# Batched transformer layer with causal attention and shared plus routed feed-forward experts

A Trainium2 kernel in raw Bass, and a series of changes to it. Each change is traced through the code, then its result is given.

The kernel runs eight batches of 256 tokens through a layer of causal attention, normalization, a router and shared plus routed feed-forward units, with one hand-ordered instruction stream per engine. TensorE projects queries and keys, which are split into three bf16 parts, stored to `scratch` and reloaded as 96-row stacks in two alternating buffers, so that a single matmul sums six part products of a head. Score units, transposed scores and value projections share three PSUM banks named `ring`, while `ybank`, `misc` and `ff` hold most of the other results. Each iteration overlaps the attention of batch i with the projections of batch i + 1 and the feed-forward work of batches i - 1 and i - 2. Counting semaphores order everything between the engines and the DMA queues: every wait names the total that the awaited step must have reached.

## The inputs

The reference program's inputs, by name, type and shape:

~~~text
L0_attn_x: float32 [8, 256, 256]
L0_attn_Wq1: float32 [256, 256]
L0_attn_Wq2: float32 [256, 256]
L0_attn_Wk: float32 [256, 256]
L0_attn_Wv: float32 [256, 256]
L0_attn_Wlam: float32 [256, 16]
L0_attn_Wo: float32 [256, 256]
L0_ffn_router_weight: float32 [8, 256]
L0_ffn_sh_gate: float32 [1024, 256]
L0_ffn_sh_up: float32 [1024, 256]
L0_ffn_sh_down: float32 [256, 1024]
L0_ffn_r_gate: float32 [128, 256]
L0_ffn_r_up: float32 [128, 256]
L0_ffn_r_down: float32 [256, 128]
~~~

## The kernel

This version passes the check below. Parts that the changes do not touch are left out, as marked.

~~~python
from contextlib import ExitStack
import concourse.bass as bass
from concourse import mybir
P = 128
B, T, D = 8, 256, 256
HEADS = 16
HEAD_DIM = D // HEADS
QHEADS = 2 * HEADS
INTER, MOE_INTER, ROUTED = 1024, 128, 8
TT = T // P
DK = D // P
FF_UNITS = (INTER + MOE_INTER) // P
SHARED_UNITS = INTER // P
QK_BLOCKS = 3 * D // P
Q_BLOCKS = 2 * D // P
QK_JOBS = QK_BLOCKS // 2
Q_JOBS = Q_BLOCKS // 2
BLOCK_HEADS = P // HEAD_DIM
PROJ_COLS = 4 * D + HEADS
Q_PARTS = (0, 0, 0, 1, 1, 2)
K_PARTS = (0, 1, 2, 0, 1, 0)
SLOTS = len(Q_PARTS)
STACK_LOADS = 2 * SLOTS
STACK_ROWS = SLOTS * HEAD_DIM
MAX_PARTS = 2
GROUPS = 8
CONSTS = 6
ROUTER_STEPS = 5
LN_STEPS = 2 * TT
NORM1_STEPS = LN_STEPS
SCALE_STEPS = 4
SCALE_GROUP, SCALE_UNIT = 3, 2
LAST_STEPS = 3
V_COLS = 32
RING = 3
STACKS = 2
X_SLOTS = 3
REST_SLOTS = 2
HALF = P // 2
Q_TILES = T // HALF
KEY_BLOCKS = D // P
S_TILE_HEADS = (8, 4, 2, 2)
S_JOBS = tuple((i, j) for i, heads in enumerate(S_TILE_HEADS) for j in range(HEADS // heads))
S_UNITS = len(S_JOBS)
T_UNITS = 3 * GROUPS
DOWN_CHUNKS = 4
QK_AT = (3, 6, 10)
X1T_AT, ROUTER_AT, LOGIT_AT = 11, 15, 19
SHARED_AT, ROUTED_AT = (1, 5, 8, 12), 18
FF_FIRST, FF_MAX, FF_Y0, FF_Y1 = 0, range(1, 4), 7, 8
FF_SCORES = {1: 4, 3: 5, 5: 6}
PROJ_CHUNKS = QK_JOBS + 1
W_PROJ = PROJ_CHUNKS
W_OUT = W_PROJ + 1
W_ROUTER = W_OUT + 1
SCALE = float(HEAD_DIM) ** -0.5
NEG = -3.0e38
EPS = 1e-5
# ... lines 59 to 61 left out
ALU = mybir.AluOpType
ACT = mybir.ActivationFunctionType
AX_X = mybir.AxisListType.X
def build_layer(nc, x, xT, w_proj, w_out, w_gu, w_down, w_router, out):
    with ExitStack() as ctx:
        def sb(name, shape, dt=F32):
            return ctx.enter_context(nc.sbuf_tensor(name, shape, dt))
        def sem(name):
            return ctx.enter_context(nc.semaphore(name))
        scratch = nc.dram_tensor("qk_parts_dram", [3, HEAD_DIM, BLOCK_HEADS, QK_JOBS, 2 * T], BF16, kind="Internal").ap()
# ... lines 72 to 80 left out
        xt_hi, xt_lo = sb("xt_hi", [P, DK, T], F32R), sb("xt_lo", [P, DK, T], F32R)
        parts = sb("parts", [P, 3, QK_JOBS, 2 * T], BF16)
        rest = sb("rest", [P, REST_SLOTS, 2 * T])
        q_stacks = [sb(f"q_stack{k}", [P, BLOCK_HEADS, Q_JOBS, 2 * T], BF16) for k in range(STACKS)]
        k_stacks = [sb(f"k_stack{k}", [P, BLOCK_HEADS, KEY_BLOCKS, T], BF16) for k in range(STACKS)]
        v_ones = sb("v_ones", [P, TT, HEADS, V_COLS])
        lam_th = sb("lam_th", [P, TT, HEADS])
# ... lines 88 to 116 left out
        GU_PIECES = ((1, slice(0, gu_cols), prob_flat[:, DK * PROJ_COLS:DK * PROJ_COLS + gu_cols]),
                     (0, slice(0, yv_cols), yv[:, :, :].rearrange("p g t -> p (g t)")),
                     (0, slice(yv_cols, gu_cols), mlp_out[:, RING, 0:gu_cols - yv_cols]))
        DOWN_PIECES = ((slice(0, RING), mlp_out[:, 0:RING, :]), (slice(RING, 2 * RING), gate_t[:, :, :]),
                       (slice(2 * RING, FF_UNITS), h_full[:, :, :]))
        W_GATE_UP = len(GU_PIECES)
        W_DOWN = W_GATE_UP + len(DOWN_PIECES)
        def proj_chunk(c):
            return slice(c * 2 * P, (c + 1) * 2 * P if c < QK_JOBS else PROJ_COLS)
        ring = [ctx.enter_context(nc.psum_tensor(f"ring{k}", [P, 512], F32)) for k in range(RING)]
        ybank = [ctx.enter_context(nc.psum_tensor(f"ybank{k}", [P, 512], F32)) for k in range(2)]
        misc = ctx.enter_context(nc.psum_tensor("misc", [P, 512], F32))
        ff = [ctx.enter_context(nc.psum_tensor(f"ff{k}", [P, 512], F32)) for k in range(2)]
# ... lines 130 to 134 left out
        wd_loaded = [sem(f"wd{n}_loaded") for n in range(len(DOWN_PIECES))]
        parts_stored = [sem(f"parts{p}_stored") for p in range(3)]
        stack_loaded, max_loaded, out_stored = sem("stack_loaded"), sem("max_loaded"), sem("out_stored")
        consts_made, const_step = sem("consts_made"), sem("const_step")
        w_hi_done, w_lo_done = sem("w_hi_done"), sem("w_lo_done")
# ... lines 140 to 158 left out
        ATTN_STEPS = 1 + 3 * TT + NORM1_STEPS
        def is_first(b):
            return b == 0
        def rest_slot(b, n):
            return rest[:, (b * QK_JOBS + n) % REST_SLOTS, :]
        def s_job(u):
            i, j = S_JOBS[u]
            heads = S_TILE_HEADS[i]
            return i, range(j * heads, (j + 1) * heads), (i + 1) * HALF
        def spot(column):
            return divmod(column, Q_JOBS)
        def psum_order(ap):
            return ap.rearrange("p (h i t) -> p h i t", h=2, i=Q_TILES)
        def part_order(p, n):
            view = "p (i h t) -> p h i t" if n < Q_JOBS else "p (h i t) -> p h i t"
            return parts[:, p, n, :].rearrange(view, h=2, i=Q_TILES)
        def qk_bank(b, n):
            return (ybank[0], ybank[1], misc if is_first(b) else ybank[0])[n]
        def load_part(queue, b, p):
            queue.wait_ge(parts_stored[p], (b + 1) * (16 * QK_JOBS))
            for s in range(SLOTS):
                rows = slice(s, STACK_ROWS, SLOTS)
                if Q_PARTS[s] == p:
                    queue.dma_start(q_stacks[b % STACKS][rows, :, :, :], scratch[p, :, :, 0:Q_JOBS, :]).then_inc(stack_loaded, 16)
                if K_PARTS[s] == p:
                    queue.dma_start(k_stacks[b % STACKS][rows, :, :, :].rearrange("p r h t -> p r (h t)"), scratch[p, :, :, Q_JOBS, :]).then_inc(stack_loaded, 16)
        block = ctx.enter_context(nc.Block())
        @block.sync
        def _(sp):
            def load_xt(b):
                if not is_first(b):
                    sp.wait_ge(xt_hi_done, b)
                    sp.wait_ge(xt_lo_done, b)
                sp.dma_start(xt_raw[:, :, :], xT[b].rearrange("(k p) t -> p k t", p=P)).then_inc(xt_loaded, 16)
            def store_part(b, n, p):
                sp.wait_ge((qk_h_done, qk_m_done, qk_l_done)[p], b * QK_JOBS + n + 1)
                sp.dma_start(scratch[p].rearrange("d r n t -> r d n t")[:, :, n, :], parts[:, p, n, :]).then_inc(parts_stored[p], 16)
            def store_parts(b, jobs):
                for n in jobs:
                    for p in range(3):
                        store_part(b, n, p)
            def load_stacks(b, parts):
                if b >= STACKS:
                    sp.wait_ge(t_full, (b - STACKS + 1) * T_UNITS)
                for p in parts:
                    load_part(sp, b, p)
            def load_max(b):
                for p, made in enumerate((max_h_done, max_l_done)):
                    sp.wait_ge(made, b + 1)
                    sp.dma_start(q_stacks[b % STACKS][STACK_ROWS + p:STACK_ROWS + p + 1, :, :, :], max_parts[:, p, :]).then_inc(max_loaded, 16)
            def load_x(b):
                if b >= X_SLOTS:
                    sp.wait_ge(out_stored, (b - X_SLOTS + 1) * 16)
                elif b > 0:
                    sp.wait_ge(w_lo_done, W_ROUTER)
                sp.dma_start(xz[b % X_SLOTS][:, :, :], x[b].rearrange("(t p) d -> p t d", p=P)).then_inc(x_loaded, 16)
            def store_out(b):
                sp.wait_ge(out_done, (b + 1) * TT)
                sp.dma_start(out[b].rearrange("(t p) d -> p t d", p=P), xz[b % X_SLOTS][:, :, :]).then_inc(out_stored, 16)
            def iteration(i, has_next=True, has_last=True):
                load_x(i)
                if has_next:
                    store_parts(i + 1, range(QK_JOBS))
                if i + 2 < B:
                    load_xt(i + 2)
                load_max(i)
                if has_next:
                    load_stacks(i + 1, range(3))
                if is_first(i):
                    for n, (units, raw) in enumerate(DOWN_PIECES):
                        sp.dma_start(raw, w_down.rearrange("(n p) d -> p n d", p=P)[:, units, :]).then_inc(wd_loaded[n], 16)
                if has_last:
                    store_out(i - 2)
            load_xt(0)
            for c in range(PROJ_CHUNKS):
                cols = proj_chunk(c)
                sp.dma_start(wp_raw[:, :, cols], w_proj[:, cols].rearrange("(k p) n -> p k n", p=P)).then_inc(wp_loaded[c], 16)
            sp.dma_start(wo_raw, w_out.rearrange("(k p) n -> p k n", p=P)).then_inc(wo_loaded, 16)
            sp.wait_ge(consts_made, 1)
            sp.dma_start(wr_raw[:, :, 0:ROUTED], w_router.rearrange("(k p) n -> p k n", p=P)).then_inc(wr_loaded, 16)
            for n, (k, cols, raw) in enumerate(GU_PIECES):
                sp.dma_start(raw, w_gu[k * P:(k + 1) * P, cols]).then_inc(wg_loaded[n], 16)
            for n, p in ((0, 0), (1, 0), (0, 1), (2, 0), (1, 1), (2, 1), (0, 2), (1, 2), (2, 2)):
                store_part(0, n, p)
            load_stacks(0, range(1, 3))
            load_xt(1)
            for i in range(B):
                iteration(i, has_next=i + 1 < B, has_last=i >= 2)
            store_out(B - 2)
            for t in range(TT):
                sp.wait_ge(out_done, (B - 1) * TT + t + 1)
                sp.dma_start(out[B - 1, t * P:(t + 1) * P, :], xz[(B - 1) % X_SLOTS][:, t, :]).then_inc(out_stored, 16)
            sp.wait_ge(out_stored, 16 * (B - 1 + TT))
        @block.gpsimd
        def _(pool):
            pool.memset(xz[2][:, :, :], 0.0).then_inc(consts_made, 1)
            pool.wait_ge(consts_made, 1)
            for k_stack in k_stacks:
                pool.memset(k_stack[STACK_ROWS:STACK_ROWS + MAX_PARTS, :, :, :], 1.0).then_inc(const_step, 1)
            pool.wait_ge(const_step, STACKS)
            pool.memset(ident[:, :], 0.0).then_inc(const_step, 1)
            pool.memset(ident_b[:, :], 0.0).then_inc(const_step, 1)
            pool.memset(mask_b[:, :], 0.0).then_inc(const_step, 1)
            pool.memset(v_ones[:, :, :, HEAD_DIM:V_COLS], 0.0).then_inc(const_step, 1)
            pool.memset(minus_half[:, :], -0.5).then_inc(const_step, 1)
            pool.wait_ge(const_step, STACKS + 5)
            for m in (ident, ident_b):
                pool.affine_select(out=m[:, :], in_=m[:, :], compare_op=ALU.not_equal, fill=1.0, base=0,
# ... lines 267 to 274 left out
            def split_xt(b):
                pool.wait_ge(xt_hi_done, b + 1)
                pool.tensor_tensor(xt_lo[:, :, :], xt_raw[:, :, :], xt_hi[:, :, :].bitcast(F32), ALU.subtract).then_inc(xt_lo_done, 1)
# ... lines 278 to 282 left out
            def first_scale(b):
                base = b * SCALE_STEPS
                pool.wait_ge(attn_step, (b + 1) * ATTN_STEPS)
                if not is_first(b):
                    pool.wait_ge(x1_done, b * TT)
                pool.tensor_scalar(ln_t[:, 0, 0, :], ln_mv[:, 0, :, 1], 1.0, EPS, ALU.mult, ALU.add).then_inc(norm1_scale, 1)
# ... lines 289 to 293 left out
            def second_scale(b):
                pool.wait_ge(norm2_step, (b + 1) * LN_STEPS)
                if not is_first(b):
                    pool.wait_ge(out_done, b * TT)
                pool.tensor_scalar(ln_t[:, 1, 0, :], ln_mv[:, 1, :, 1], 1.0, EPS, ALU.mult, ALU.add).then_inc(norm2_scale, 1)
                pool.wait_ge(norm2_scale, 2 * b + 1)
                pool.tensor_tensor(ln_t[:, 1, 1, :], ln_t[:, 1, 0, :], minus_half[:, :], ALU.pow).then_inc(norm2_scale, 1)
            def third_part(b, n):
                if not is_first(b):
                    pool.wait_ge(parts_stored[2], b * (16 * QK_JOBS))
                pool.wait_ge(qk_m_done, b * QK_JOBS + n + 1)
                pool.tensor_tensor(part_order(2, n), psum_order(rest_slot(b, n)), part_order(1, n), ALU.subtract).then_inc(qk_l_done, 1)
            def split_weight(n, lo, raw, hi):
                pool.wait_ge(mlp_w_hi_done, n)
                pool.tensor_tensor(lo, raw, hi.bitcast(F32), ALU.subtract).then_inc(mlp_w_lo_done, 1)
# ... lines 309 to 330 left out
            def iteration(i, has_next, has_prev, has_last):
                if has_next:
                    split_xt(i + 1)
                if has_prev:
                    first_scale(i - 1)
                if has_next:
                    for n in range(QK_JOBS):
                        rest_part(i + 1, n)
                        third_part(i + 1, n)
                if has_last:
                    add_shared(i - 2)
                    add_routed(i - 2)
                if has_prev:
                    h_rests(i - 1, range(FF_MAX[-1]))
                causal(i, range(0, 1))
                if has_prev:
                    h_rests(i - 1, FF_MAX[-1:])
                for g in range(1, GROUPS):
                    causal(i, range(g, g + 1))
                    if has_last and g == SCALE_GROUP:
                        second_scale(i - 2)
                    if has_prev and g - 1 in FF_SCORES:
                        n = FF_SCORES[g - 1]
                        h_rests(i - 1, range(n, n + 1))
                if has_prev:
                    h_rests(i - 1, range(FF_Y0, FF_UNITS))
                if is_first(i):
                    for n, (units, raw) in enumerate(DOWN_PIECES):
                        split_weight(W_GATE_UP + n + 1, wd_lo[:, units, :], raw, wd_hi[:, units, :])
# ... lines 360 to 376 left out
        def _(act):
            def copy(o, i):
                return nc.scalar.activation(o, i, ACT.Copy)
            def split_xt(b):
                act.wait_ge(xt_loaded, (b + 1) * 16)
                copy(xt_hi[:, :, :], xt_raw[:, :, :]).then_inc(xt_hi_done, 1)
# ... lines 383 to 386 left out
            def first_part(b, n):
                act.wait_ge(qk_full, b * QK_JOBS + n + 1)
                if not is_first(b):
                    act.wait_ge(parts_stored[0], b * (16 * QK_JOBS))
                copy(part_order(0, n), psum_order(qk_bank(b, n)[:, :])).then_inc(qk_h_done, 1)
            def second_part(b, n):
                act.wait_ge(qk_rest_done, b * QK_JOBS + n + 1)
                if not is_first(b):
                    act.wait_ge(parts_stored[1], b * (16 * QK_JOBS))
                copy(part_order(1, n), psum_order(rest_slot(b, n))).then_inc(qk_m_done, 1)
            def values(b, t):
                act.wait_ge(v_full, b * TT + t + 1)
                copy(v_ones[:, t, :, 0:HEAD_DIM], ring[1 + t][:, 0:D].rearrange("p (h d) -> p h d", h=HEADS)).then_inc(v_copied, 1)
                act.activation(lam_th[:, t, :], ring[1 + t][:, D:D + HEADS], ACT.Tanh, scale=0.5).then_inc(v_done, 1)
# ... lines 401 to 418 left out
            def h_first(b, n):
                act.wait_ge(h_done, b * FF_UNITS + n + 1)
                copy(h_hi[:, n, :], h_full[:, n % RING, :]).then_inc(h_hi_done, 1)
# ... lines 422 to 444 left out
            def copy_shared(b):
                act.wait_ge(shared_full, b + 1)
                if not is_first(b):
                    act.wait_ge(z2_shared_done, b)
                copy(shared_out, ff[1][:, :].rearrange("p (t d) -> p t d", t=TT)).then_inc(shared_copied, 1)
            def scale_routed(b):
                act.wait_ge(routed_full, b + 1)
                act.wait_ge(router_step, (b + 1) * ROUTER_STEPS)
                if not is_first(b):
                    act.wait_ge(z2_done, b * TT)
                for t in range(TT):
                    act.activation(routed_out[:, t, :], ff[0][:, t * D:(t + 1) * D], ACT.Copy,
                                   scale=comb[:, 5, t:t + 1]).then_inc(routed_copied, 1)
            def iteration(i, has_next, has_prev, has_last):
                if has_next:
                    split_xt(i + 1)
                    raw_part(i + 1, 0)
                    first_part(i + 1, 0)
                    second_part(i + 1, 0)
                    raw_part(i + 1, 1)
                    first_part(i + 1, 1)
                if has_prev:
                    first_norm(i - 1)
                if has_next:
                    second_part(i + 1, 1)
                    raw_part(i + 1, 2)
                    first_part(i + 1, 2)
                if has_prev:
                    x1T_first(i - 1)
                if has_next:
                    second_part(i + 1, 2)
                if has_last:
                    copy_shared(i - 2)
                if has_prev:
                    router(i - 1)
                if has_last:
                    scale_routed(i - 2)
                if has_prev:
                    router_exp(i - 1)
                    mlp_units(i - 1, (FF_FIRST,))
                max_first(i)
                if has_prev:
                    mlp_units(i - 1, FF_MAX)
                if is_first(i):
                    act.wait_ge(mlp_w_lo_done, 1)
                exps(i, 0)
                if has_prev:
                    h_first(i - 1, FF_MAX[-1])
                for g in range(1, GROUPS):
                    exps(i, g)
                    if has_prev and g in FF_SCORES:
                        gate_tanh(i - 1, FF_SCORES[g])
                    if has_prev and g - 1 in FF_SCORES:
                        h_first(i - 1, FF_SCORES[g - 1])
                if is_first(i):
                    for n, (units, raw) in enumerate(DOWN_PIECES):
                        split_weight(wd_hi[:, units, :], raw, wd_loaded[n], mlp_w_hi_done)
                if has_prev:
                    gate_tanh(i - 1, FF_Y0)
                    gate_tanh(i - 1, FF_Y1)
                    h_first(i - 1, FF_Y0)
                if has_next:
                    values(i + 1, 0)
                yT_first(i)
                if has_prev:
                    h_first(i - 1, FF_Y1)
                if has_next:
                    values(i + 1, 1)
            def split_weight(hi, raw, loaded, done=w_hi_done):
                act.wait_ge(loaded, 16)
                copy(hi, raw).then_inc(done, 1)
            split_xt(0)
            for c in range(QK_JOBS):
                split_weight(wp_hi[:, :, proj_chunk(c)], wp_raw[:, :, proj_chunk(c)], wp_loaded[c])
                if c > 0:
                    first_part(0, c - 1)
            split_weight(wp_hi[:, :, proj_chunk(QK_JOBS)], wp_raw[:, :, proj_chunk(QK_JOBS)], wp_loaded[QK_JOBS])
            second_part(0, 0)
            first_part(0, QK_JOBS - 1)
            for n in range(1, QK_JOBS):
                second_part(0, n)
            act.wait_ge(consts_made, CONSTS)
            for t in range(TT):
                values(0, t)
            load_part(act, 0, 0)
            split_weight(wo_hi[:, :, :], wo_raw, wo_loaded)
            split_weight(wr_hi[:, :, :], wr_raw, wr_loaded)
            for n, (k, cols, raw) in enumerate(GU_PIECES):
                split_weight(wg_hi[:, k, cols], raw, wg_loaded[n], mlp_w_hi_done)
            for i in range(B):
                iteration(i, i + 1 < B, i >= 1, i >= 2)
            first_norm(B - 1)
            x1T_first(B - 1)
            router(B - 1, ybank[1])
            mlp_units(B - 1, range(1))
            router_exp(B - 1)
            mlp_units(B - 1, range(1, FF_UNITS))
            h_first(B - 1, FF_UNITS - 1)
        @block.tensor
        def _(pe):
# ... lines 545 to 548 left out
            def qk_job(b, n):
                if n == 0:
                    pe.wait_ge(xt_hi_done, b + 1)
                    pe.wait_ge(xt_lo_done, b + 1)
                if is_first(b):
                    pe.wait_ge(w_hi_done, n + 1)
                    pe.wait_ge(w_lo_done, n + 1)
                elif n == QK_JOBS - 1:
                    pe.wait_ge(qk_raw_done, (b - 1) * QK_JOBS + 1)
                    pe.wait_ge(qk_h_done, b * QK_JOBS + 1)
                elif b == 1:
                    pe.wait_ge(qk_h_done, n + 1)
                    pe.wait_ge(qk_rest_done, n + 1)
                elif n == 0:
                    pe.wait_ge(z1_done, b - 1)
                else:
                    pe.wait_ge(y2_done, (b - 1) * TT)
                for h in range(2):
                    f = slice((2 * n + h) * P, (2 * n + h + 1) * P)
                    for k in range(DK):
                        mm = product(qk_bank(b, n)[:, h * T:(h + 1) * T], wp_hi[:, k, f], wp_lo[:, k, f],
                                     xt_hi[:, k, :], xt_lo[:, k, :], k == 0, k == DK - 1)
                mm.then_inc(qk_full, 1)
            def v_job(b, t):
                q = slice(t * P, (t + 1) * P)
                w = slice(3 * D, PROJ_COLS)
                for k in range(DK):
                    mm = product(ring[1 + t][:, 0:D + HEADS], xt_hi[:, k, q], xt_lo[:, k, q], wp_hi[:, k, w], wp_lo[:, k, w],
                                 k == 0, k == DK - 1)
                mm.then_inc(v_full, 1)
            def keys_of(b, rows, n, tokens):
                block, row = divmod(n, BLOCK_HEADS)
                return k_stacks[b % STACKS][rows, row, block, tokens]
            def q_pair(b, rows, n, columns):
                block, row = divmod(n, BLOCK_HEADS)
                return q_stacks[b % STACKS][rows, row, block, columns]
            def s_unit(b, u):
                if u == 0:
                    if not is_first(b):
                        pe.wait_ge(exp_done, b * T_UNITS - RING + 1)
                elif u < RING:
                    pe.wait_ge(v_done, b * TT + u)
                else:
                    pe.wait_ge(max_done, b * S_UNITS + u - RING + 1)
                bank = ring[u % RING]
                i, columns, keys = s_job(u)
                o = bank[:, 0:len(columns) * keys].rearrange("p (h k) -> p h k", k=keys)
                pe.matmul(o[:, :, keys - HALF:keys], ident_b[:, :], mask_b[:, :].unsqueeze(1).to_broadcast([P, len(columns), HALF]),
                          start=True, stop=False, skip_group_check=True)
                rows = slice(0, STACK_ROWS)
                for j, c in enumerate(columns):
                    row, block = spot(c)
                    mm = pe.matmul(o[:, j, :], q_stacks[b % STACKS][rows, row, block, i * P:(i + 1) * P], k_stacks[b % STACKS][rows, row, block, 0:keys],
                                   start=False, stop=True, skip_group_check=True)
                mm.then_inc(s_full, 1)
            def max_job(b, has_prev):
                pe.wait_ge(max_done, b * S_UNITS + S_UNITS)
                if has_prev:
                    pe.wait_ge(x1T_lo_done, b)
                mm = pe.transpose(misc[0:HEADS * Q_TILES, 0:P], neg_max[:, :, :].rearrange("p c i -> p (c i)"), ident[:, :])
                mm.then_inc(maxT_full, 1)
            def t_group(b, g):
                rows = slice(0, STACK_ROWS + MAX_PARTS)
                for u in range(3):
                    if g == 0:
                        pe.wait_ge(max_done, b * S_UNITS + S_UNITS - RING + u + 1)
                    else:
                        pe.wait_ge(exp_done, b * T_UNITS + 3 * (g - 1) + u + 1)
                    if u < 2:
                        n = 2 * g + u
                        mm = pe.matmul(ring[u][:, :], keys_of(b, rows, n, slice(0, P)), q_pair(b, rows, n, slice(0, 2 * T)), start=True, stop=True)
                    else:
                        for j in range(2):
                            n = 2 * g + j
                            mm = pe.matmul(ring[u][:, j * T:(j + 1) * T], keys_of(b, rows, n, slice(P, T)), q_pair(b, rows, n, slice(T, 2 * T)),
                                           start=True, stop=True)
                    mm.then_inc(t_full, 1)
# ... lines 626 to 647 left out
            def y_jobs(b, t):
                for k, (done, full) in enumerate(((y1_done, y1_full), (y2_done, y2_full))):
                    if t == 0:
                        pe.wait_ge(yv_done, b * GROUPS + (k + 1) * (GROUPS // 2))
                        pe.wait_ge(yv_done, b * GROUPS + GROUPS - 1 + k)
                    else:
                        pe.wait_ge(done, b * TT + t)
                    for j in range(4):
                        mm = pe.transpose(ybank[k][:, j * P:(j + 1) * P], yv[:, 4 * k + j, t * P:(t + 1) * P], ident[:, :])
                    mm.then_inc(full, 1)
            def yT_job(b):
                pe.wait_ge(max_l_done, b + 1)
                for t in range(TT):
                    pe.wait_ge(y_done, b * TT + t + 1)
                    for k in range(DK):
                        mm = pe.transpose(misc[:, k * T + t * P:k * T + (t + 1) * P], y1[:, t, k * P:(k + 1) * P], ident[:, :])
                mm.then_inc(yT_full, 1)
            def wo_job(b):
                pe.wait_ge(yT_hi_done, b + 1)
                pe.wait_ge(yT_lo_done, b + 1)
                pe.wait_ge(y1_done, (b + 1) * TT)
                if is_first(b):
                    pe.wait_ge(w_hi_done, W_OUT)
                    pe.wait_ge(w_lo_done, W_OUT)
                for t in range(TT):
                    q = slice(t * P, (t + 1) * P)
                    for k in range(DK):
                        mm = product(ybank[0][:, t * D:(t + 1) * D], yT_hi[:, k, q], yT_lo[:, k, q], wo_hi[:, k, :], wo_lo[:, k, :],
                                     k == 0, k == DK - 1)
                mm.then_inc(wo_full, 1)
# ... lines 678 to 684 left out
            def gu_units(b, units, router_first=True):
                for n in units:
                    if n == 0:
                        pe.wait_ge(x1T_hi_done, b + 1)
                        pe.wait_ge(x1T_lo_done, b + 1)
                        if router_first:
                            if not is_first(b):
                                pe.wait_ge(routed_copied, b * TT)
                            pe.wait_ge(logitT_done, b + 1)
                    if n == 1:
                        if router_first:
                            pe.wait_ge(top_done, (b + 1) * TT)
                        else:
                            pe.wait_ge(z2_shared_done, b)
                    if n > 1:
# ... lines 700 to 702 left out
                    for j in range(2):
                        f = slice((2 * n + j) * P, (2 * n + j + 1) * P)
                        for k in range(DK):
                            mm = product(ff[n % 2][:, j * T:(j + 1) * T], wg_hi[:, k, f], wg_lo[:, k, f], x1T_hi[:, k, :], x1T_lo[:, k, :],
                                         k == 0, k == DK - 1)
                    mm.then_inc(gu_full, 1)
            def router_job(b, bank=ff[0]):
                pe.wait_ge(x1T_hi_done, b + 1)
                pe.wait_ge(x1T_lo_done, b + 1)
                if not is_first(b):
                    pe.wait_ge(h_done, b * FF_UNITS)
                else:
                    pe.wait_ge(w_hi_done, W_ROUTER)
                    pe.wait_ge(w_lo_done, W_ROUTER)
# ... lines 717 to 719 left out
            def logit_job(b, bank=ff[1]):
                if not is_first(b) and bank is ff[1]:
                    pe.wait_ge(shared_copied, b)
                pe.wait_ge(logitT_done, b + 1)
# ... lines 724 to 726 left out
            def down(bank, t, units, first, last):
                for n in units:
                    q = slice(t * P, (t + 1) * P)
                    mm = product(bank[:, t * D:(t + 1) * D], h_hi[:, n, q], h_lo[:, n, q], wd_hi[:, n, :], wd_lo[:, n, :],
                                 n == first, n == last)
                return mm
            def shared_chunk(b, c, bank=ff[1]):
                half = SHARED_UNITS * TT // DOWN_CHUNKS
                t, n = divmod(c * half, SHARED_UNITS)
                if t == 0:
                    pe.wait_ge(h_lo_done, b * FF_UNITS + n + half)
                mm = down(bank, t, range(n, n + half), 0, SHARED_UNITS - 1)
                if c == DOWN_CHUNKS - 1:
                    mm.then_inc(shared_full, 1)
            def routed_job(b, bank=ff[0]):
                if bank is ff[0]:
                    pe.wait_ge(logitT_done, b + 2)
                pe.wait_ge(h_lo_done, (b + 1) * FF_UNITS)
                for t in range(TT):
                    mm = down(bank, t, range(SHARED_UNITS, FF_UNITS), SHARED_UNITS, FF_UNITS - 1)
                mm.then_inc(routed_full, 1)
            def iteration(i, has_next, has_prev, has_last):
                if i == 2:
                    pe.wait_ge(mlp_w_lo_done, W_DOWN)
                pe.wait_ge(stack_loaded, (i + 1) * (16 * STACK_LOADS))
                for u in range(S_UNITS):
                    s_unit(i, u)
                    if has_next and u in QK_AT:
                        qk_job(i + 1, QK_AT.index(u))
                    if has_last and u in SHARED_AT:
                        shared_chunk(i - 2, SHARED_AT.index(u))
                    if has_prev and u == X1T_AT:
                        x1T_job(i - 1)
                    if has_prev and u == ROUTER_AT:
                        router_job(i - 1)
                    if has_last and u == ROUTED_AT:
                        routed_job(i - 2)
                    if has_prev and u == LOGIT_AT:
                        logit_job(i - 1)
                if has_prev:
                    gu_units(i - 1, (FF_FIRST,))
                max_job(i, has_prev)
                if has_prev:
                    gu_units(i - 1, FF_MAX)
                pe.wait_ge(max_loaded, (i + 1) * (16 * MAX_PARTS))
                for g in range(GROUPS + 2):
                    if g < GROUPS:
                        t_group(i, g)
                    if g in FF_SCORES and has_prev:
                        gu_units(i - 1, (FF_SCORES[g],))
                    if g >= 2:
                        pv_group(i, g - 2, has_next)
                y_jobs(i, 0)
                if has_prev:
                    gu_units(i - 1, (FF_Y0,))
                y_jobs(i, 1)
                if has_prev:
                    gu_units(i - 1, (FF_Y1,))
                if has_next:
                    v_job(i + 1, 0)
                yT_job(i)
                if has_next:
                    v_job(i + 1, 1)
                wo_job(i)
            for n in range(QK_JOBS):
                qk_job(0, n)
            pe.wait_ge(w_hi_done, W_PROJ)
            pe.wait_ge(w_lo_done, W_PROJ)
            for t in range(TT):
                v_job(0, t)
            pe.wait_ge(consts_made, CONSTS)
            for i in range(B):
                iteration(i, i + 1 < B, i >= 1, i >= 2)
            for c in range(DOWN_CHUNKS - 1):
                shared_chunk(B - 2, c)
            routed_job(B - 2, ring[1])
            x1T_job(B - 1)
            shared_chunk(B - 2, DOWN_CHUNKS - 1)
            router_job(B - 1, ybank[1])
# ... lines 806 to 816 left out
        def _(dve):
            def stepper(semaphore, done):
                count = [done]
                def step(ins):
                    count[0] = count[0] + 1
                    ins.then_inc(semaphore, 1)
                def settle():
                    dve.wait_ge(semaphore, count[0])
                return step, settle
            def norm_stats(which, z, step, settle):
                for t in range(TT):
                    step(dve.bn_stats(ln_stats[:, which, t, :], z[:, t, :]))
            def norm_mean(which, step, settle):
                settle()
                for t in range(TT):
                    step(dve.bn_aggr(ln_mv[:, which, t, :], ln_stats[:, which, t, :]))
# ... lines 833 to 835 left out
            def qk_rest(b, n):
# ... lines 837 to 839 left out
                dve.tensor_tensor(psum_order(rest_slot(b, n)), psum_order(qk_bank(b, n)[:, :]), part_order(0, n), ALU.subtract).then_inc(qk_rest_done, 1)
            def row_max(b, u):
                dve.wait_ge(s_full, b * S_UNITS + u + 1)
                i, columns, keys = s_job(u)
                dve.tensor_reduce(neg_max[:, columns.start:columns.stop, i], ring[u % RING][:, 0:len(columns) * keys].rearrange("p (h k) -> p h k", k=keys),
                                  AX_X, ALU.max,
                                  negate=True).then_inc(max_done, 1)
# ... lines 847 to 849 left out
            def mlp_unit(b, n):
                dve.wait_ge(gate_th_done, b * FF_UNITS + n + 1)
                dve.scalar_tensor_tensor(gate_t[:, n % RING, :], gate_t[:, n % RING, :], 1.0, ff[n % 2][:, 0:T], ALU.add,
                                         ALU.mult).then_inc(gate_done, 1)
                dve.wait_ge(gate_done, b * FF_UNITS + n + 1)
                if n >= RING:
                    dve.wait_ge(h_lo_done, b * FF_UNITS + n - RING + 1)
                dve.scalar_tensor_tensor(h_full[:, n % RING, :], gate_t[:, n % RING, :], 0.5, ff[n % 2][:, T:2 * T], ALU.mult,
                                         ALU.mult).then_inc(h_done, 1)
# ... lines 859 to 862 left out
                def heads(bank):
                    return bank[:, :].rearrange("p (h c) -> p h c", c=V_COLS)
                def wide(r):
                    return r.unsqueeze(2).to_broadcast([P, HEADS, HEAD_DIM])
# ... lines 867 to 882 left out
            def yT_second(b):
                dve.wait_ge(yT_hi_done, b + 1)
                dve.tensor_tensor(yT_lo[:, :, :], misc[:, :].rearrange("p (k t) -> p k t", k=DK), yT_hi[:, :, :].bitcast(F32),
                                  ALU.subtract).then_inc(yT_lo_done, 1)
            def add_input(b):
                dve.wait_ge(wo_full, b + 1)
                dve.wait_ge(x_loaded, (b + 1) * 16)
                z = xz[b % X_SLOTS]
                dve.tensor_tensor(z[:, :, :], ybank[0][:, :].rearrange("p (t d) -> p t d", t=TT), z[:, :, :], ALU.add).then_inc(z1_done, 1)
                dve.wait_ge(z1_done, b + 1)
            def x1T_second(b):
                dve.wait_ge(x1T_hi_done, b + 1)
                dve.tensor_tensor(x1T_lo[:, :, :], misc[:, :].rearrange("p (k t) -> p k t", k=DK), x1T_hi[:, :, :].bitcast(F32),
                                  ALU.subtract).then_inc(x1T_lo_done, 1)
# ... lines 897 to 923 left out
            def second_norm_start(b, step, settle):
                dve.wait_ge(z2_done, (b + 1) * TT)
                norm_stats(1, xz[b % X_SLOTS], step, settle)
                norm_mean(1, step, settle)
            def second_norm_end(b):
                dve.wait_ge(norm2_scale, 2 * (b + 1))
# ... lines 930 to 933 left out
            def last_tile(t, step, settle):
                z = xz[(B - 1) % X_SLOTS][:, t, :]
                one = slice(t, t + 1)
                dve.wait_ge(last_shared_full, t + 1)
                dve.tensor_tensor(z, last_shared[t][:, t * D:(t + 1) * D], z, ALU.add).then_inc(last_shared_added, 1)
                dve.wait_ge(last_routed_full, t + 1)
                dve.wait_ge(last_shared_added, t + 1)
                dve.wait_ge(router_step, B * ROUTER_STEPS)
                step(dve.scalar_tensor_tensor(z, last_routed[t][:, t * D:(t + 1) * D], comb[:, 5, one], z, ALU.mult, ALU.add))
                settle()
                step(dve.bn_stats(ln_stats[:, 1, t, :], z))
                settle()
                step(dve.bn_aggr(ln_mv[:, 1, t, :], ln_stats[:, 1, t, :]))
                dve.wait_ge(last_scale, 2 * (t + 1))
                dve.tensor_scalar(z, z, ln_mv[:, 1, t, 0:1], ln_t[:, 1, 1, one], ALU.subtract, ALU.mult).then_inc(out_done, 1)
            def iteration(i, has_prev, has_last):
                attn = stepper(attn_step, i * ATTN_STEPS)
                router_steps = stepper(router_step, (i - 1) * ROUTER_STEPS)
                norm2 = stepper(norm2_step, (i - 2) * LN_STEPS)
                if has_prev:
                    before = stepper(attn_step, i * ATTN_STEPS - NORM1_STEPS + TT)
                for u in range(S_UNITS):
                    row_max(i, u)
                    if has_prev:
                        if u == 0:
                            norm_mean(0, *before)
                        if u - 2 == X1T_AT:
                            x1T_second(i - 1)
                        if u - 1 == LOGIT_AT:
                            router_top(i - 1, router_steps[0])
                if has_prev:
                    mlp_unit(i - 1, FF_FIRST)
                max_second(i)
                attn[0](dve.tensor_scalar(lam[:, :, :], lam_th[:, :, :], 0.5, 0.5, ALU.mult, ALU.add))
                if has_prev:
                    for n in FF_MAX:
                        mlp_unit(i - 1, n)
                        if n == FF_MAX[0]:
                            router_sum(i - 1, *router_steps)
                for g in range(GROUPS):
                    if g == 0 and is_first(i):
                        dve.wait_ge(mlp_w_lo_done, W_GATE_UP)
                    if has_prev and g + 1 in FF_SCORES:
                        mlp_unit(i - 1, FF_SCORES[g + 1])
                    evacuate_pv(i, g)
                    if has_last:
                        if g == 0:
                            second_norm_start(i - 2, *norm2)
                        elif g == SCALE_GROUP + 2:
                            second_norm_end(i - 2)
                normalize_y(i, 0, *attn)
                if has_prev:
                    mlp_unit(i - 1, FF_Y0)
                normalize_y(i, 1, *attn)
                if has_prev:
                    mlp_unit(i - 1, FF_Y1)
                yT_second(i)
                add_input(i)
                norm_stats(0, xz[i % X_SLOTS], *attn)
            def split_weight(n, lo, raw, hi):
                dve.wait_ge(w_hi_done, n)
                dve.tensor_tensor(lo, raw, hi.bitcast(F32), ALU.subtract).then_inc(w_lo_done, 1)
            def split_mlp_weight(n, lo, raw, hi):
                dve.wait_ge(mlp_w_hi_done, n)
                dve.tensor_tensor(lo, raw, hi.bitcast(F32), ALU.subtract).then_inc(mlp_w_lo_done, 1)
            split_xt(0)
            for c in range(QK_JOBS):
                split_weight(c + 1, wp_lo[:, :, proj_chunk(c)], wp_raw[:, :, proj_chunk(c)], wp_hi[:, :, proj_chunk(c)])
                if c > 0:
                    qk_rest(0, c - 1)
            split_weight(W_PROJ, wp_lo[:, :, proj_chunk(QK_JOBS)], wp_raw[:, :, proj_chunk(QK_JOBS)], wp_hi[:, :, proj_chunk(QK_JOBS)])
            qk_rest(0, QK_JOBS - 1)
            split_weight(W_OUT, wo_lo[:, :, :], wo_raw, wo_hi[:, :, :])
# ... lines 1007 to 1011 left out
            first = stepper(attn_step, B * ATTN_STEPS - NORM1_STEPS + TT)
            norm_mean(0, *first)
            x1T_second(B - 1)
            add_shared(B - 2)
# ... lines 1016 to 1030 left out
_OUT = ((B, T, D), "float32")
def kernel(**inputs):
# ... lines 1033 to 1037 left out
    up = np.concatenate([a["ffn_sh_up"], a["ffn_r_up"]]).reshape(FF_UNITS, 1, P, D)
    q_cols = np.concatenate([a["attn_Wq1"], a["attn_Wq2"]], axis=1).reshape(D, Q_JOBS, BLOCK_HEADS, 2, HEAD_DIM)
    q_cols = q_cols.transpose(0, 1, 3, 2, 4).reshape(D, 2 * D)
    arrays = {
# ... lines 1042 to 1051 left out
    args = {n: nc.dram_tensor(n, v.shape, mybir.dt.from_np(v.dtype), kind="ExternalInput").ap() for n, v in arrays.items()}
    out = nc.dram_tensor("out", _OUT[0], F32, kind="ExternalOutput").ap()
# ... lines 1054 to 1056 left out
~~~

## The check

Each version is built for the chip and then run in the instruction-level simulator with its race detector on. The run must end, and the outputs must be finite and agree with the reference within bounds. A version can fail by a data race (a PSUM bank conflict among them), a semaphore race, a deadlock, NaN or inf, wrong values, a read of memory that it has not written, or a refusal by the build. The simulator fills memory that was never written with NaN and refuses most reads of bytes that still belong to an earlier tile.

## Change 1, to the kernel above

~~~diff
--- before.py
+++ after.py
@@ -174,14 +174,6 @@
             return parts[:, p, n, :].rearrange(view, h=2, i=Q_TILES)
         def qk_bank(b, n):
             return (ybank[0], ybank[1], misc if is_first(b) else ybank[0])[n]
-        def load_part(queue, b, p):
-            queue.wait_ge(parts_stored[p], (b + 1) * (16 * QK_JOBS))
-            for s in range(SLOTS):
-                rows = slice(s, STACK_ROWS, SLOTS)
-                if Q_PARTS[s] == p:
-                    queue.dma_start(q_stacks[b % STACKS][rows, :, :, :], scratch[p, :, :, 0:Q_JOBS, :]).then_inc(stack_loaded, 16)
-                if K_PARTS[s] == p:
-                    queue.dma_start(k_stacks[b % STACKS][rows, :, :, :].rearrange("p r h t -> p r (h t)"), scratch[p, :, :, Q_JOBS, :]).then_inc(stack_loaded, 16)
         block = ctx.enter_context(nc.Block())
         @block.sync
         def _(sp):
@@ -197,11 +189,17 @@
                 for n in jobs:
                     for p in range(3):
                         store_part(b, n, p)
-            def load_stacks(b, parts):
+            def load_stacks(b):
                 if b >= STACKS:
                     sp.wait_ge(t_full, (b - STACKS + 1) * T_UNITS)
-                for p in parts:
-                    load_part(sp, b, p)
+                for p in range(3):
+                    sp.wait_ge(parts_stored[p], (b + 1) * (16 * QK_JOBS))
+                    for s in range(SLOTS):
+                        rows = slice(s, STACK_ROWS, SLOTS)
+                        if Q_PARTS[s] == p:
+                            sp.dma_start(q_stacks[b % STACKS][rows, :, :, :], scratch[p, :, :, 0:Q_JOBS, :]).then_inc(stack_loaded, 16)
+                        if K_PARTS[s] == p:
+                            sp.dma_start(k_stacks[b % STACKS][rows, :, :, :].rearrange("p r h t -> p r (h t)"), scratch[p, :, :, Q_JOBS, :]).then_inc(stack_loaded, 16)
             def load_max(b):
                 for p, made in enumerate((max_h_done, max_l_done)):
                     sp.wait_ge(made, b + 1)
@@ -223,7 +221,7 @@
                     load_xt(i + 2)
                 load_max(i)
                 if has_next:
-                    load_stacks(i + 1, range(3))
+                    load_stacks(i + 1)
                 if is_first(i):
                     for n, (units, raw) in enumerate(DOWN_PIECES):
                         sp.dma_start(raw, w_down.rearrange("(n p) d -> p n d", p=P)[:, units, :]).then_inc(wd_loaded[n], 16)
@@ -240,8 +238,8 @@
                 sp.dma_start(raw, w_gu[k * P:(k + 1) * P, cols]).then_inc(wg_loaded[n], 16)
             for n, p in ((0, 0), (1, 0), (0, 1), (2, 0), (1, 1), (2, 1), (0, 2), (1, 2), (2, 2)):
                 store_part(0, n, p)
-            load_stacks(0, range(1, 3))
             load_xt(1)
+            load_stacks(0)
             for i in range(B):
                 iteration(i, has_next=i + 1 < B, has_last=i >= 2)
             store_out(B - 2)
@@ -526,7 +524,6 @@
             act.wait_ge(consts_made, CONSTS)
             for t in range(TT):
                 values(0, t)
-            load_part(act, 0, 0)
             split_weight(wo_hi[:, :, :], wo_raw, wo_loaded)
             split_weight(wr_hi[:, :, :], wr_raw, wr_loaded)
             for n, (k, cols, raw) in enumerate(GU_PIECES):
@@ -745,12 +742,17 @@
                 for t in range(TT):
                     mm = down(bank, t, range(SHARED_UNITS, FF_UNITS), SHARED_UNITS, FF_UNITS - 1)
                 mm.then_inc(routed_full, 1)
+            def first_scores(b):
+                pe.wait_ge(stack_loaded, (b + 1) * (16 * STACK_LOADS))
+                s_unit(b, 0)
             def iteration(i, has_next, has_prev, has_last):
                 if i == 2:
                     pe.wait_ge(mlp_w_lo_done, W_DOWN)
-                pe.wait_ge(stack_loaded, (i + 1) * (16 * STACK_LOADS))
+                if not has_prev:
+                    first_scores(i)
                 for u in range(S_UNITS):
-                    s_unit(i, u)
+                    if u > 0:
+                        s_unit(i, u)
                     if has_next and u in QK_AT:
                         qk_job(i + 1, QK_AT.index(u))
                     if has_last and u in SHARED_AT:
@@ -787,6 +789,7 @@
                 yT_job(i)
                 if has_next:
                     v_job(i + 1, 1)
+                    first_scores(i + 1)
                 wo_job(i)
             for n in range(QK_JOBS):
                 qk_job(0, n)
@@ -952,11 +955,13 @@
                 norm2 = stepper(norm2_step, (i - 2) * LN_STEPS)
                 if has_prev:
                     before = stepper(attn_step, i * ATTN_STEPS - NORM1_STEPS + TT)
-                for u in range(S_UNITS):
+                if not has_prev:
+                    row_max(i, 0)
+                else:
+                    norm_mean(0, *before)
+                for u in range(1, S_UNITS):
                     row_max(i, u)
                     if has_prev:
-                        if u == 0:
-                            norm_mean(0, *before)
                         if u - 2 == X1T_AT:
                             x1T_second(i - 1)
                         if u - 1 == LOGIT_AT:
@@ -988,6 +993,8 @@
                 if has_prev:
                     mlp_unit(i - 1, FF_Y1)
                 yT_second(i)
+                if i + 1 < B:
+                    row_max(i + 1, 0)
                 add_input(i)
                 norm_stats(0, xz[i % X_SLOTS], *attn)
             def split_weight(n, lo, raw, hi):
~~~

The change issues all of batch 0's stack loads on the sync queue after `load_xt(1)`, and moves each later batch's first score unit and its `row_max` into the end of the preceding iteration. Two things are to be checked: whether `first_scores(i + 1)` finds `ring[0]` released and `stack_loaded` reachable before `wo_job(i)`, and whether `row_max(i + 1, 0)` overwrites `neg_max` only after its last batch-`i` reader.

`s_unit(i + 1, 0)` waits for `exp_done` at `b * T_UNITS - RING + 1`, that is 24(i + 1) - 2, the count for batch i's unit 21, the last that `t_group` puts in `ring[0]`. `v_job` writes `ring[1 + t]`. `load_stacks(i + 1)` issues 12 DMAs of 16, the awaited 192 per batch. Ahead of it on the sync queue stand `load_x(i)`, `store_parts(i + 1, range(QK_JOBS))`, `load_xt(i + 2)` and `load_max(i)`. The projections and `max_job(i)` that feed them precede `first_scores(i + 1)` on TensorE, and none needs `wo_job(i)`. The bank is free and the count is reachable.

`max_job(i)` transposes `neg_max` before `first_scores(i + 1)` in TensorE's stream. `row_max(i + 1, 0)` waits for `s_full` at 22(i + 1) + 1, attached to that unit's last matmul. The Trainium skill's TensorE page says that matmuls, transposes included, complete in program order, so the read ends before VectorE writes. `load_max(i)` also awaits both halves of the maximum before the stacks load. `wo_job(i)` needs `yT_second(i)`, which stands ahead of `row_max(i + 1, 0)`, so no circle closes.

Verdict: it passes the check.

Result: the version passed the check.

## Change 2, to the kernel above

~~~diff
--- before.py
+++ after.py
@@ -526,7 +526,6 @@
             act.wait_ge(consts_made, CONSTS)
             for t in range(TT):
                 values(0, t)
-            load_part(act, 0, 0)
             split_weight(wo_hi[:, :, :], wo_raw, wo_loaded)
             split_weight(wr_hi[:, :, :], wr_raw, wr_loaded)
             for n, (k, cols, raw) in enumerate(GU_PIECES):
~~~

The change removes the call `load_part(act, 0, 0)` from the scalar engine's startup and leaves the sync queue's `load_stacks(0, range(1, 3))` as it was. Two things are to be checked: whether `stack_loaded` reaches `16 * STACK_LOADS` for the tensor engine's wait in iteration 0, and whether every row of `q_stacks[0]` and `k_stacks[0]` that `s_unit(0, u)` reads has been written.

`STACK_LOADS` is 12, so iteration 0 on TensorE opens with a wait for `stack_loaded` at 192. `load_stacks(0, range(1, 3))` issues four DMAs for part 1 (query slots 3 and 4, key slots 1 and 4) and two for part 2 (query slot 5, key slot 2). Six DMAs of 16 give 96. The next increments would come from `load_stacks(1, range(3))` in the sync queue's `iteration(0)`, behind `store_parts(1, range(QK_JOBS))`. Its first wait is `qk_h_done` at 4, while batch 0 supplies 3. The fourth comes from ScalarE's `first_part(1, 0)`, which waits for `qk_full` at 4. That count comes from `qk_job(1, 0)`, issued on TensorE after `s_unit(0, 3)`, behind the wait for 192. TensorE, ScalarE and the sync queue wait on one another in a circle.

`s_unit(0, u)` reads rows 0 to 95 of both stacks. Query slots 0, 1, 2 and key slots 0, 3, 5 have no load, which leaves 48 of 96 rows unwritten in each. That second fault is never reached, because the wait stands ahead of every such read.

Verdict: it deadlocks.

Result: the version deadlocked.

~~~text
DeadlockException: Deadlock detected!
simulate(): machine quiescent with 52 timeline(s) still parked — deadlock:
  core 0 I-1177: parked on SemWait { wait: SyncWait { sync_type: semaphore, id: 128, ant_name: Some("qk_full"), wait_mode: sem_ge_imm, wait_value: Some(4), wait_reg: None }, receive_overhead_ns: 4 }
  core 0 I-2406: parked on DeviceAcquire { device: Engine { engine: PE, component: WAIT_STAGE }, role: OTHER, parts: DeviceParts { mask: 65535, mode: 0 } }
  core 0 I-2406: parked on SemWait { wait: SyncWait { sync_type: semaphore, id: 117, ant_name: Some("stack_loaded"), wait_mode: sem_ge_imm, wait_value: Some(192), wait_reg: None }, receive_overhead_ns: 29 }
  core 0 I-2407: parked on DeviceAcquire { device: Engine { engine: PE, component: WAIT_STAGE }, role: OTHER, parts: DeviceParts { mask: 65535, mode: 0 } }
[cut]
~~~

## Change 3, on top of change 1

~~~diff
--- before.py
+++ after.py
@@ -955,13 +955,11 @@
                 norm2 = stepper(norm2_step, (i - 2) * LN_STEPS)
                 if has_prev:
                     before = stepper(attn_step, i * ATTN_STEPS - NORM1_STEPS + TT)
-                if not has_prev:
-                    row_max(i, 0)
-                else:
-                    norm_mean(0, *before)
-                for u in range(1, S_UNITS):
+                for u in range(S_UNITS):
                     row_max(i, u)
                     if has_prev:
+                        if u == 0:
+                            norm_mean(0, *before)
                         if u - 2 == X1T_AT:
                             x1T_second(i - 1)
                         if u - 1 == LOGIT_AT:
@@ -993,8 +991,6 @@
                 if has_prev:
                     mlp_unit(i - 1, FF_Y1)
                 yT_second(i)
-                if i + 1 < B:
-                    row_max(i + 1, 0)
                 add_input(i)
                 norm_stats(0, xz[i % X_SLOTS], *attn)
             def split_weight(n, lo, raw, hi):
~~~

The change returns `row_max(i, 0)` and the `norm_mean` after it to the vector engine's main score loop, while the tensor engine still issues `first_scores(i + 1)` before `wo_job(i)`. Two things are to be checked: whether `ring[0]` keeps the early scores until `row_max(i + 1, 0)` reads them, and whether the waits on `s_full`, `max_done` and `wo_full` can all be met in the new order.

`first_scores(i + 1)` fills `ring[0]`, and after it TensorE issues `wo_job(i)` into `ybank[0]`, then `s_unit(i + 1, 1)` into `ring[1]`, any `shared_chunk` at u = 1 into `ff[1]`, and `s_unit(i + 1, 2)` into `ring[2]`. The next writer of `ring[0]` is `s_unit(i + 1, 3)`, which waits for `max_done` at 22(i + 1) + 1. Batches 0 to i supply 22(i + 1) of these, so the last is the increment of `row_max(i + 1, 0)` itself. The scores stay until they are read.

`add_input(i)` waits for `wo_full` at i + 1. TensorE reaches `wo_job(i)` after `first_scores(i + 1)`, which waits only for `stack_loaded` and `exp_done`. The sync queue loads those stacks behind `load_max(i)`, whose maxima are made before VectorE's tail. `wo_job(i)` takes `yT_lo_done` from `yT_second(i)`, ahead of `add_input(i)`. VectorE then meets `row_max(i + 1, 0)`, whose `s_full` count was raised by matmuls ahead of `wo_job(i)`, and its increment releases `s_unit(i + 1, 3)`. Every wait points to earlier work.

Verdict: it passes the check.

Result: the version passed the check.
